# A change to a kernel

A Trainium2 kernel in raw Bass. Each change is traced through the code before it is run; then its result is given, and at the end why.

## The inputs

From the reference program:

~~~python
kernel_name = 'mk_macaron_d1_jaxref_r8_9af496'
~~~

The reference program's inputs, by name, type and shape:

~~~text
L0_attn_x: float32 [16, 256, 128]
L0_attn_W_in: float32 [256, 128]
L0_attn_conv_w: float32 [128, 1, 5]
L0_attn_conv_b: float32 [128]
L0_attn_a_param: float32 [128]
L0_attn_W_out: float32 [128, 128]
L0_attn_ln_w: float32 [128]
L0_attn_ln_b: float32 [128]
L0_ffn_router_weight: float32 [32, 128]
L0_ffn_router_bias: float32 [32]
L0_ffn_gate_w: float32 [32, 64, 128]
L0_ffn_up_w: float32 [32, 64, 128]
L0_ffn_down_w: float32 [32, 128, 64]
L0_ffn_shared_gate_w: float32 [128, 128]
L0_ffn_shared_up_w: float32 [128, 128]
L0_ffn_shared_down_w: float32 [128, 128]
~~~

## The kernel

This version passes the check below. Parts that the changes do not touch are left out, as marked.

~~~python
from contextlib import ExitStack
import concourse.bass as bass
from concourse import mybir
F32 = mybir.dt.float32
F32R = mybir.dt.float32r
I32 = mybir.dt.int32
ALU = mybir.AluOpType
ACT = mybir.ActivationFunctionType
AX = mybir.AxisListType
P = 128
SEQS, SEQ = 16, 256
BLK = 512
NBLK = SEQS * SEQ // BLK
TT = BLK // P
SB = BLK // SEQ
E, I = 32, 64
NPAIR = E * I // P
NT = NPAIR + 1
NG, PG = 4, E // 4
GTOP, TOP = 2, 4
SCALE = 2.5
K = 5
PADK = K // 2
EPS = 1e-5
FAR, GONE = -2.0e38, -3.0e38
LAG = 3
AHEAD = 4
ORDER = [(1, b) for b in range(AHEAD)] + [f for b in range(NBLK - AHEAD) for f in ((4, b), (1, b + AHEAD))]
ORDER += [(4, b) for b in range(NBLK - AHEAD, NBLK)]
RING = 4
BANKS = 2
NBATCH = 14
EARLY = 2
WARM = 14
BATCHES = (0, NBATCH - 1) + tuple(range(1, NBATCH - 1))
BY_SCALAR = range(3, 6)
LOWS_BEHIND = (6, 7, 8, 9)
LATE = 10
LATE_TILES = (1, 3, 5, 7)
FIRST_LATE_TILE = 13
def lows_by_vector(n):
    return sum(i not in BY_SCALAR for i in range(n))
def pair_tile(q):
    return 4 + 12 * (q // 4) + q % 4
SHARED = 52
def gate_tile(j):
    return pair_tile(j - 1) if j else SHARED
def up_tile(j):
    return gate_tile(j) + (4 if j else 1)
def down_tile(j):
    return gate_tile(j) + (8 if j else 2)
CHUNKS = ((0, 2), (2, 4), (4, 8), (8, 12), (12, 16))
def chunk_of(q):
    return next(c for c, (lo, hi) in enumerate(CHUNKS) if lo <= q < hi)
WIN_G, WIN_V, WOUT, WROUTER = 0, 1, 2, 3
class Steps:
    def __init__(self, engine, sem, base):
        self.engine, self.sem, self.base, self.n = engine, sem, base, 0
    def done(self, instruction):
        instruction.then_inc(self.sem, 1)
        self.n += 1
    def wait(self):
        self.engine.wait_ge(self.sem, self.base + self.n)
def macaron_kernel(nc, x, W_in, conv_w, conv_b, a_param, W_out, ln_w, ln_b, router_w, router_b,
# ... lines 65 to 67 left out
    with ExitStack() as ctx:
        def sb(name, shape, dt=F32):
            return ctx.enter_context(nc.sbuf_tensor(name, shape, dt))
        def psum(name):
            return ctx.enter_context(nc.psum_tensor(name, [P, BLK], F32))
        def sem(name):
            return ctx.enter_context(nc.semaphore(name))
# ... lines 75 to 81 left out
        side_te = side_td[:, :, 0:E]
        raw = sb("raw", [P, NPAIR * 4, P])
        wb = raw[:, :, :].rearrange("p (q c) d -> p q (c d)", q=NPAIR)
        wT_hbm = nc.dram_tensor("wT_hbm", [E, BLK], F32, kind="Internal").ap()
        wt_hi = sb("wt_hi", [P, NBATCH * 4, P], F32R)
        wt_lo = sb("wt_lo", [P, NBATCH * 4, P], F32R)
        ident = sb("ident", [P, P])
        spread = [sb(f"spread{q}", [P, TT, P]) for q in range(EARLY)]
        neg_ident = sb("neg_ident", [P, P], F32R)
        zeros = sb("zeros", [P, P])
# ... lines 92 to 105 left out
        decay = sb("decay", [P, BLK])
        silu_sb = sb("silu_sb", [P, BLK])
        weighted = [sb("weighted0", [P, BLK]), sb("weighted1", [P, BLK])]
        hid = [sb(f"hid{n}", [P, BLK]) for n in range(RING)]
        hid_hi = [sb(f"hid_hi{n}", [P, BLK], F32R) for n in range(RING)]
        hid_lo = [sb(f"hid_lo{n}", [P, BLK], F32R) for n in range(RING)]
        LN = (1, 2, 3, 4)
# ... lines 113 to 122 left out
        def spare(k, b):
            return b % 2 == 1 and (k == 4 or k == 1 and b < AHEAD)
        def hi_of(k, b):
            return spare_xT[0][:, :] if spare(k, b) else xT_hi[k][:, :]
        def lo_of(k, b):
            return spare_xT[1][:, :] if spare(k, b) else xT_lo[k][:, :]
        x_ln = sb("x_ln", [P, TT, P])
        x_res = sb("x_res", [P, TT, P])
# ... lines 131 to 175 left out
        first_var = sem("first_var")
        first_normed = sem("first_normed")
        pool_const = sem("pool_const")
        dve_const = sem("dve_const")
        a_done = sem("a_done")
        w_transposed = sem("w_transposed")
        w_hi_done = sem("w_hi_done")
        w_lo_done = sem("w_lo_done")
        w_rest = sem("w_rest")
        w_lo_copied = sem("w_lo_copied")
        wT_stored = sem("wT_stored")
        early_spread = sem("early_spread")
        early_copied = sem("early_copied")
        wb_loaded = [sem(f"wb_loaded{c}") for c in range(len(CHUNKS))]
        gate_ready = sem("gate_ready")
        up_ready = sem("up_ready")
        silu_done = sem("silu_done")
        weighted_done = sem("weighted_done")
        hid_done = sem("hid_done")
        hid_hi_done = sem("hid_hi_done")
        hid_lo_done = sem("hid_lo_done")
        down_done = sem("down_done")
        ffn_copied = {k: sem(f"ffn_copied{k}") for k in (1, 4)}
        ffn_transposed = {k: sem(f"ffn_transposed{k}") for k in (1, 4)}
        ffn_added = {k: sem(f"ffn_added{k}") for k in (1, 4)}
        ln_stats = {k: sem(f"ln_stats{k}") for k in LN}
        ln_scale = {k: sem(f"ln_scale{k}") for k in LN}
        ln_normed = {k: sem(f"ln_normed{k}") for k in LN}
        xn_transposed = {k: sem(f"xn_transposed{k}") for k in (1, 2, 4)}
        xT_hi_done = {k: sem(f"xT_hi_done{k}") for k in (1, 2, 4)}
        xT_lo_done = {k: sem(f"xT_lo_done{k}") for k in (1, 2, 4)}
        logits_ready = {k: sem(f"logits_ready{k}") for k in (1, 4)}
        logit_silu_done = {k: sem(f"logit_silu_done{k}") for k in (1, 4)}
        route = {k: sem(f"route{k}") for k in (1, 4)}
        route_transposed = {k: sem(f"route_transposed{k}") for k in (1, 4)}
        wT_done = {k: sem(f"wT_done{k}") for k in (1, 4)}
        x_ln_loaded = sem("x_ln_loaded")
# ... lines 213 to 228 left out
        ROUTE = 26
        def at(table, b):
            return [(name, slot, b) for name, slot in table.items()]
        def even(first, last, n=ROUTE):
            return tuple(first + int(i * (last - first) * 2 / (n - 1) + 0.5) / 2 for i in range(n))
        ADD = {"copy ffn 1": 1, "transpose ffn 1": 4, "add ffn 1": 8.5}
        PROJECT = {"stats 2": 1.5, "meanvar 2": 2, "norm 2": 2, "normalise 2": 3, "transpose 2": 9, "xT high 2": 9,
# ... lines 236 to 239 left out
        PREPARE = {"transpose 1": 0, "xT high 1": 1, "xT low 1": 1, "router 1": 2, "silu logits 1": 3,
                   "route 1": even(2, 12), "weights 1": 13}
        MIXER = {"conv": (0, 0, 0, 0, 0.5, 1.5), "y high": 5, "y low": 5, "mixer out": 9, "mixer sum": 12.5,
# ... lines 243 to 245 left out
        OUTPUT = {"copy ffn 4": 2, "transpose ffn 4": 5, "halve ffn": 6, "add ffn 4": 7}
        NEXT = {"stats 1": 13.5, "meanvar 1": 15, "norm 1": 14, "normalise 1": 16}
        BEGIN = [
# ... lines 249 to 253 left out
            [
                ({"copy ffn 1": 2, "transpose ffn 1": 3, "add ffn 1": 5.5}, 0),
                ({"stats 2": 5.5, "meanvar 2": 5.5, "norm 2": 6, "normalise 2": 7, "transpose 2": 10, "xT high 2": 10,
                  "xT low 2": 10, "mixer gate": 11, "tanh gate": 11, "mixer value": 13, "copy value": 13,
                  "add ln_b": 16}, 0),
                ({"conv": (15, 15.5, 16.5, 16.5, None, None)}, 0),
                ({"transpose 1": 0, "xT high 1": 0, "xT low 1": 0, "router 1": 1, "silu logits 1": 3,
                  "route 1": even(2, 12), "weights 1": 14}, 2),
                ({"stats 1": 11, "meanvar 1": 14.5, "norm 1": 14, "normalise 1": 16}, 3),
            ],
            [
                ({"conv": (None, None, None, None, 0, 0), "y high": 0, "y low": 1, "mixer out": 6, "mixer sum": 6.5,
                  "stats 3": 6.5}, 0),
                ({"meanvar 3": 6.5, "norm 3": 7, "normalise 3": 8, "scale 3": 8, "x2": 9, "stats 4": 13,
# ... lines 268 to 275 left out
            [
                ({"transpose 4": 0, "xT high 4": 0, "xT low 4": 0.5, "router 4": 2, "silu logits 4": 4,
                  "route 4": even(2.5, 12.5), "weights 4": 15}, 0),
                ({"conv": (0, 0, 0, 0.5, 1.5, 2.5), "y high": 3, "y low": 3, "mixer out": 6, "mixer sum": 8,
                  "stats 3": 12}, 1),
                ({"copy ffn 1": 1, "transpose ffn 1": 4, "add ffn 1": 3.5}, 2),
# ... lines 282 to 284 left out
        END = [
            [
                ({"conv": (0.5, 1, 1.5, 2.5, 3.5, 4.5), "y high": 5, "y low": 4, "mixer out": 7, "mixer sum": 7.5,
                  "stats 3": 8.5}, 5),
                ({"meanvar 3": 10, "norm 3": 10, "normalise 3": 11, "scale 3": 11, "x2": 12, "stats 4": 14,
# ... lines 290 to 297 left out
            [
                ({"conv": (0, 0, 0.5, 0.5, 2.5, 3.5), "y high": 5, "y low": 5, "mixer out": 7, "mixer sum": 8,
                  "stats 3": 8.5}, 6),
                ({"meanvar 3": 10, "norm 3": 10, "normalise 3": 12, "scale 3": 12, "x2": 12, "stats 4": 14,
# ... lines 302 to 308 left out
                  "route 4": even(2.5, 12), "weights 4": 14}, 6),
                ({"copy ffn 4": 2, "transpose ffn 4": 5, "halve ffn": 5, "add ffn 4": 9}, 4),
                ({"stats 2": 0.5, "meanvar 2": 2, "norm 2": 0, "normalise 2": 2, "transpose 2": 9, "xT high 2": 9,
                  "xT low 2": 8.5, "mixer gate": 10, "tanh gate": 10, "mixer value": 11, "copy value": 12,
                  "add ln_b": 12}, 7),
                ({"conv": (13, 13.5, 14, 14.5, 15, 15.5), "y high": 16, "y low": 16}, 7),
            ],
            [
                ({"mixer out": 1, "mixer sum": 0.5, "stats 3": 1, "meanvar 3": 1, "norm 3": 1, "normalise 3": 2,
                  "scale 3": 2, "x2": 3, "stats 4": 4, "meanvar 4": 5, "norm 4": 5, "normalise 4": 7,
                  "transpose 4": 8, "xT high 4": 9, "xT low 4": 9, "router 4": 10, "silu logits 4": 11,
                  "route 4": even(10, 14), "weights 4": 15}, 7),
                ({"copy ffn 4": 1, "transpose ffn 4": 3, "halve ffn": 6, "add ffn 4": 6}, 5),
            ],
            [
                ({"copy ffn 4": 2, "transpose ffn 4": 7, "halve ffn": 7, "add ffn 4": 13}, 6),
            ],
        ]
        def steps_beside(k, b):
            u = ORDER.index((k, b))
            if u < len(BEGIN):
                return [step for table, block in BEGIN[u] for step in at(table, block)]
            if u >= len(ORDER) - len(END):
                return [step for table, block in END[u - len(ORDER)] for step in at(table, block)]
            if k == 1:
                return at(MIXER, b - 2) + at(ROUTE4, b - 3) + at(OUTPUT, b - 4) + at(NEXT, b + 1)
            return at(NORM4, b + 1) + at(PROJECT, b + 2) + at(ADD, b + 3) + at(PREPARE, b + 4)
        def due(steps, name, slot):
            return [b for step, when, b in steps if step == name and when == slot]
        def parts_due(steps, name, slot):
            return [(part, b) for step, when, b in steps if step == name
                    for part, part_slot in enumerate(when) if part_slot == slot]
        LOGITS_READ = 2
        MIX = K + 1
        block = ctx.enter_context(nc.Block())
        setup_banks = 2 * [gate_ps[0], gate_ps[1], mixed] + [gate_ps[1], up_ps[1], mixed, down_ps] + 4 * [mixed]
        rest_banks = {3: up_ps[0], 4: up_ps[1], 5: down_ps}
        early_bank = [side, routed]
        first_logits = up_ps[1][:, :].rearrange("p (t d) -> p t d", t=TT)[:, :, 0:E]
        def setup_bank(n):
            return setup_banks[n][:, :]
        def rest_bank(n):
            return rest_banks[n][:, :]
        def batch(t, i):
            return t[:, 4 * BATCHES[i]:4 * BATCHES[i] + 4, :].rearrange("p n c -> p (n c)")
        def first_tile(k, b):
            return ORDER.index((k, b)) * NT
        def first_pair(k, b):
            return ORDER.index((k, b)) * NPAIR
        FIRST_LOW_ON_VECTOR = len(ORDER) * NT - 2
        last_bank = [side, mixed]
        @block.sync
        def _(sp):
            def load_x_ln(b):
                if b > 0:
                    sp.wait_ge(ln_normed[1], b)
                sp.dma_start(x_ln[:, :, :], x_blk[b]).then_inc(x_ln_loaded, 16)
            def load_x_res(b):
                if b > 0:
                    sp.wait_ge(ffn_added[1], b)
                sp.dma_start(x_res[:, :, :], x_blk[b]).then_inc(x_res_loaded, 16)
            def broadcast_weights(k, b):
                u = ORDER.index((k, b))
                sp.wait_ge(wT_done[k], b + 1)
                if u > 0:
                    for c, loaded in enumerate(wb_loaded):
                        if c > 0 or u > 1:
                            sp.wait_ge(loaded, (u if c else u - 1) * 32)
                sp.dma_start(wT_hbm.rearrange("e (t p) -> (e t) p", t=TT), wT[k][:, :]).then_inc(wT_stored, 16)
                sp.wait_ge(wT_stored, u * 16 + 16)
                for c, (lo, hi) in enumerate(CHUNKS):
                    if u == 0 and hi == EARLY:
                        continue
                    if u == 0:
                        sp.wait_ge(w_transposed, min(hi + 1, NBATCH))
                        sp.wait_ge(w_rest, max(min(hi + 1, BY_SCALAR[-1] + 1) - BY_SCALAR[0], 1))
                    else:
                        sp.wait_ge(weighted_done, (u - 1) * NPAIR + hi)
                    for half in range(2):
                        rows = wT_hbm.rearrange("(q h) t -> h q t", h=2)[half, lo:hi, :]
                        sp.dma_start(wb[half * I:half * I + I, lo:hi, :], rows.partition_broadcast(I))\
                          .then_inc(wb_loaded[c], 16)
            def store(b):
                sp.wait_ge(ffn_added[4], b + 1)
                sp.dma_start(out_blk[b], x3[:, :, :]).then_inc(x3_free, 16)
            load_x_ln(0)
            sp.dma_start(raw[:, WIN_G:WOUT, :], W_in.rearrange("(n p) h -> p n h", p=P))\
              .then_inc(raw_loaded[0], 16)
            sp.dma_start(raw[:, WOUT, :], W_out).then_inc(raw_loaded[0], 16)
            sp.wait_ge(dve_const, 1)
            sp.dma_start(raw[0:E, WROUTER, :], router_w).then_inc(raw_loaded[0], 16)
            for n, w in enumerate((sh_gate, sh_up, sh_down)):
                sp.dma_start(raw[:, 52 + n, :], w).then_inc(raw_loaded[NBATCH - 1], 16)
            gate_v = gate_w.rearrange("e i h -> (e i) h").rearrange("(n p) h -> p n h", p=P)
            up_v = up_w.rearrange("e i h -> (e i) h").rearrange("(n p) h -> p n h", p=P)
            down_v = down_w.rearrange("e h i -> h e i")
            for q in range(4):
                for n, (tile, view) in enumerate(((gate_tile, gate_v), (up_tile, up_v))):
                    sp.dma_start(raw[:, tile(4 * q + 1):tile(4 * q + 1) + 4, :], view[:, 4 * q:4 * q + 4, :])\
                      .then_inc(raw_loaded[1 + 3 * q + n], 16)
                dst = raw[:, down_tile(4 * q + 1):down_tile(4 * q + 1) + 4, :]
                sp.dma_start(dst.rearrange("p n (e i) -> p (n e) i", e=2), down_v[:, 8 * q:8 * q + 8, :])\
                  .then_inc(raw_loaded[3 + 3 * q], 16)
                if q == 1:
# ... lines 413 to 415 left out
            for u, (k, m) in enumerate(ORDER):
                if k == 1 and m < AHEAD:
                    if m > 0:
                        load_x_res(m)
# ... lines 420 to 426 left out
                        load_x_ln(m + AHEAD + 1)
                elif m > NBLK - AHEAD:
                    store(m - 1)
                if u + 1 < len(ORDER):
                    broadcast_weights(*ORDER[u + 1])
            for half in range(2):
                sp.wait_ge(ffn_added[4], NBLK + half)
                rows = slice(2 * half, 2 * half + 2)
                sp.dma_start(out_blk[NBLK - 1][:, rows, :], x3[:, rows, :]).then_inc(x3_free, 16)
            sp.wait_ge(x3_free, 16 + 16 * (NBLK + 1))
        @block.gpsimd
        def _(pool):
            def hidden_low(k, b, j):
                n = first_tile(k, b) + j
                s = n % RING
                pool.wait_ge(hid_hi_done, n + 1)
                nc.gpsimd.tensor_tensor(hid_lo[s][:, :], hid[s][:, :], hid_hi[s][:, :].bitcast(F32), ALU.subtract)\
                  .then_inc(hid_lo_done, 1)
            def norm_scale(k, b):
                st = Steps(pool, ln_scale[k], b * 4)
                pool.wait_ge(ln_stats[k], b * 2 + 2)
                st.done(nc.gpsimd.tensor_tensor(neg_mean[k][:, :], zeros[:, 0:TT], meanvar[k][:, :, 0],
                                                ALU.subtract))
                st.done(nc.gpsimd.tensor_tensor(var_eps[k][:, :], meanvar[k][:, :, 1], eps[:, :], ALU.add))
                st.wait()
                st.done(nc.gpsimd.tensor_tensor(rstd[k][:, :], var_eps[k][:, :], neg_half[:, :], ALU.pow))
                st.wait()
                st.done(nc.gpsimd.tensor_tensor(shift[k][:, :], neg_mean[k][:, :], rstd[k][:, :], ALU.mult))
            def output_add(b):
                pool.wait_ge(halved_done, b + 1)
                pool.wait_ge(x3_free, 16 + b * 16)
                nc.gpsimd.tensor_tensor(x3[:, :, :], ffn_half[:, :, :], x2[b % 3][:, :, :], ALU.add)\
                  .then_inc(ffn_added[4], 1)
            def unit(k, m):
                steps = steps_beside(k, m)
                for j in range(NT):
                    for b in due(steps, "norm 3", j):
                        norm_scale(3, b)
                    for b in due(steps, "scale 3", j):
                        pool.wait_ge(ln_normed[3], b + 1)
                        nc.gpsimd.tensor_tensor(scaled[:, :, :], normed[3][:, :, :],
                                                lnw_b[:, :].unsqueeze(1).broadcast_to([P, TT, P]), ALU.mult)\
                          .then_inc(scaled_done, 1)
                    for b in due(steps, "x2", j):
                        pool.wait_ge(x1_b_done, b + 1)
                        pool.wait_ge(scaled_done, b + 1)
                        if b >= 3:
                            pool.wait_ge(ffn_added[4], b - 2)
                        nc.gpsimd.tensor_tensor(x2[b % 3][:, :, :], scaled[:, :, :], x1_b[:, :, :], ALU.add)\
                          .then_inc(x2_done, 1)
                    for b in due(steps, "add ffn 4", j):
                        output_add(b)
                    for b in due(steps, "norm 4", j):
                        norm_scale(4, b)
                    for b in due(steps, "norm 2", j):
                        norm_scale(2, b)
                    for b in due(steps, "add ln_b", j):
                        bc = lnb_b[:, :].unsqueeze(1).broadcast_to([P, TT, P])
                        if b > 0:
                            pool.wait_ge(x2_done, b)
                        nc.gpsimd.tensor_tensor(x1_b[:, :, :], x1[b % 2][:, :, :], bc, ALU.add).then_inc(x1_b_done, 1)
                    for b in due(steps, "y low", j):
                        pool.wait_ge(y_hi_done, b + 1)
                        nc.gpsimd.tensor_tensor(y_lo[:, :], y[:, :], y_hi[:, :].bitcast(F32),
                                                ALU.subtract).then_inc(y_lo_done, 1)
                    for b in due(steps, "norm 1", j):
                        norm_scale(1, b)
                    if first_tile(k, m) + j < FIRST_LOW_ON_VECTOR:
                        hidden_low(k, m, j)
            const = Steps(pool, pool_const, 0)
            nc.gpsimd.memset(x3[:, 0, 0:1], 0.0).then_inc(x3_free, 16)
            const.done(nc.gpsimd.memset(zeros[:, :], 0.0))
            const.done(nc.gpsimd.memset(neg_half[:, :], -0.5))
            const.done(nc.gpsimd.memset(eps[:, :], EPS))
            const.wait()
            const.done(nc.gpsimd.affine_select(out=ident[:, :], in_=zeros[:, :], fill=1.0,
                                               compare_op=ALU.not_equal, base=0,
                                               pattern=[[-1, P]], channel_multiplier=1))
            assert const.n == 4
            pool.wait_ge(first_var, 1)
            nc.gpsimd.tensor_tensor(rstd[1][:, :], var_eps[1][:, :], neg_half[:, :], ALU.pow).then_inc(ln_scale[1], 4)
            const.done(nc.gpsimd.affine_select(
                out=beat_at[:, :, :], in_=zeros[:, 0:NG * NG].rearrange("p (g h) -> p g h", g=NG),
                fill=1e-37, compare_op=ALU.is_gt, base=0, pattern=[[1, NG], [-1, NG]], channel_multiplier=0))
            for q in range(EARLY):
                for t in range(TT):
                    const.done(nc.gpsimd.affine_select(
                        out=spread[q][:, t, :].rearrange("p (h i) -> p h i", h=2),
                        in_=zeros[:, :].rearrange("p (h i) -> p h i", h=2), fill=1.0, compare_op=ALU.not_equal,
                        base=-2 * TT * q - t, pattern=[[-TT, 2], [0, I]], channel_multiplier=1))
            assert const.n == 5 + EARLY * TT
            pool.wait_ge(vec_loaded, 16 * 2)
            for k, m in ORDER:
                unit(k, m)
        @block.scalar
        def _(act):
            def weight_high(i):
                act.wait_ge(w_transposed, i + 1)
                nc.scalar.activation(batch(wt_hi, i), setup_bank(i), ACT.Copy).then_inc(w_hi_done, 1)
            def weight_low(i):
                act.wait_ge(w_rest, i - BY_SCALAR[0] + 1)
                nc.scalar.activation(batch(wt_lo, i), rest_bank(i), ACT.Copy).then_inc(w_lo_copied, 1)
            def silu_tile(k, b, j):
                n = first_tile(k, b) + j
                act.wait_ge(gate_ready, n + 1)
                if j == 0 and n > 0:
                    act.wait_ge(hid_done, n - NT + 1)
                bank = gate_ps[n % BANKS]
                nc.scalar.activation(bank[:, :] if j else silu_sb[:, :], bank[:, :], ACT.Silu).then_inc(silu_done, 1)
            def hidden_high(k, b, j):
                n = first_tile(k, b) + j
                s = n % RING
                act.wait_ge(hid_done, n + 1)
                if n >= RING:
                    act.wait_ge(down_done, n - RING + 1)
                nc.scalar.activation(hid_hi[s][:, :], hid[s][:, :], ACT.Copy).then_inc(hid_hi_done, 1)
            def ffn_copy(k, b):
                act.wait_ge(down_done, first_tile(k, b) + NT)
                nc.scalar.activation(ffn_sb[k][:, :], down_ps[:, :], ACT.Copy).then_inc(ffn_copied[k], 1)
            def halve_ffn(b):
                act.wait_ge(ffn_transposed[4], b + 1)
                if b > 0:
                    act.wait_ge(ffn_added[4], b)
                nc.scalar.activation(ffn_half[:, :, :], side_td, ACT.Copy, scale=0.5).then_inc(halved_done, 1)
            def xT_high(k, b):
                act.wait_ge(xn_transposed[k], b + 1)
                nc.scalar.activation(hi_of(k, b), side[:, :], ACT.Copy).then_inc(xT_hi_done[k], 1)
            def silu_logits(k, b):
                act.wait_ge(route[k], b * ROUTE + 2)
                nc.scalar.activation(logit_silu[:, :, :], logit[:, :, :], ACT.Silu)\
                  .then_inc(logit_silu_done[k], 1)
            def wT_copy(k, b):
                act.wait_ge(route_transposed[k], b + 1)
                u = ORDER.index((k, b))
                if u > 0:
                    act.wait_ge(wT_stored, u * 16)
                nc.scalar.activation(wT[k][:, :], side[:, 0:P], ACT.Copy).then_inc(wT_done[k], 1)
            def normalise(k, b, src):
                act.wait_ge(ln_scale[k], b * 4 + 4)
                if k == 2 and b > 0:
                    act.wait_ge(res_done, b)
                for t in range(TT):
                    last = nc.scalar.activation(normed[k][:, t, :], src[:, t, :], ACT.Identity,
                                                bias=shift[k][:, t:t + 1], scale=rstd[k][:, t:t + 1])
                last.then_inc(ln_normed[k], 1)
            def unit(k, m, before):
                steps = steps_beside(k, m)
                for j in range(NT):
                    if before is not None or j > 0:
                        silu_tile(k, m, j)
                    if before is None and j - 1 in LATE_TILES:
                        weight_high(LATE + LATE_TILES.index(j - 1))
                    if j == 0:
                        if before is not None:
                            hidden_high(*before, NT - 1)
                    else:
                        hidden_high(k, m, j - 1)
                    for b in due(steps, "normalise 3", j):
# ... lines 585 to 631 left out
            act.wait_ge(pool_const, 1)
            nc.scalar.activation(silu_sb[:, 0:1], zeros[:, 0:1], ACT.Silu)
            act.dma_start(bias_b[:, :], router_b.partition_broadcast(P)).then_inc(bias_loaded, 16)
            act.dma_start(a_raw[:, :], a_param.unsqueeze(1)).then_inc(taps_loaded, 16)
# ... lines 636 to 639 left out
            for i in range(LATE):
# ... lines 641 to 651 left out
                if i == 2:
                    silu_logits(1, 0)
            for q in range(EARLY):
                act.wait_ge(early_spread, q + 1)
                nc.scalar.activation(wb[:, q, :], early_bank[q][:, :], ACT.Copy).then_inc(early_copied, 1)
            for u, (k, m) in enumerate(ORDER):
                unit(k, m, ORDER[u - 1] if u else None)
            hidden_high(4, NBLK - 1, NT - 1)
            act.wait_ge(down_done, len(ORDER) * NT)
            for half in range(2):
                cols = slice(half * SEQ, half * SEQ + SEQ)
                nc.scalar.activation(ffn_sb[4][:, cols], down_ps[:, cols], ACT.Copy).then_inc(ffn_copied[4], 1)
        @block.vector
        def _(dve):
            V = nc.vector
            def weight_low(i):
                dve.wait_ge(w_hi_done, i + 1)
                V.tensor_tensor(batch(wt_lo, i), setup_bank(i), batch(wt_hi, i).bitcast(F32),
                                ALU.subtract).then_inc(w_lo_done, 1)
            def weigh_tile(k, b, j):
                n = first_tile(k, b) + j
                dve.wait_ge(silu_done, n + 1)
                u = n // NT
                if u == 0 and j <= EARLY:
                    dve.wait_ge(early_copied, j)
                else:
                    dve.wait_ge(wb_loaded[chunk_of(j - 1)], u * 32 if j <= EARLY else u * 32 + 32)
                V.tensor_tensor(weighted[j % 2][:, :], gate_ps[n % BANKS][:, :], wb[:, j - 1, :], ALU.mult)\
                 .then_inc(weighted_done, 1)
            def hidden_tile(k, b, j):
                n = first_tile(k, b) + j
                dve.wait_ge(up_ready, n + 1)
                if j:
                    dve.wait_ge(weighted_done, first_pair(k, b) + j)
                else:
                    dve.wait_ge(silu_done, n + 1)
                if n >= RING:
                    dve.wait_ge(hid_lo_done, n - RING + 1)
                factor = weighted[j % 2] if j else silu_sb
                V.tensor_tensor(hid[n % RING][:, :], factor[:, :], up_ps[n % BANKS][:, :], ALU.mult)\
                 .then_inc(hid_done, 1)
            def last_hidden_low(n):
                s = n % RING
                dve.wait_ge(hid_hi_done, n + 1)
                if n == FIRST_LOW_ON_VECTOR:
                    dve.wait_ge(hid_lo_done, n)
                V.tensor_tensor(hid_lo[s][:, :], hid[s][:, :], hid_hi[s][:, :].bitcast(F32), ALU.subtract)\
                 .then_inc(hid_lo_done, 1)
            def norm_stats(k, src):
                for t in range(TT):
                    last = V.bn_stats(stats[k][:, t, :], src[:, t, :])
                last.then_inc(ln_stats[k], 1)
            def norm_meanvar(k, b):
                dve.wait_ge(ln_stats[k], b * 2 + 1)
                V.memset(hold[:, k:k + 1], 0.0)
                for t in range(TT):
                    last = V.bn_aggr(meanvar[k][:, t, :], stats[k][:, t, :])
                last.then_inc(ln_stats[k], 1)
            def xT_low(k, b):
                dve.wait_ge(xT_hi_done[k], b + 1)
                V.tensor_tensor(lo_of(k, b), side[:, :], hi_of(k, b).bitcast(F32), ALU.subtract)\
                 .then_inc(xT_lo_done[k], 1)
            def by_group(t):
                return t[:, :, :].rearrange("p t (g c) -> p t g c", g=NG)
            def per_group(t):
                return t[:, :].rearrange("p (t g) -> p t g", t=TT)
            def over_group(t):
                return per_group(t).unsqueeze(3).broadcast_to([P, TT, NG, PG])
            def route_step(k, b, st, n):
                logits = first_logits if (k, b) == ORDER[0] else side_te
                if n == 0:
                    dve.wait_ge(logits_ready[k], b + 1)
                    return st.done(V.tensor_scalar(tiny[:, :, :], logits, -1e-9, 1e-8, ALU.is_ge, ALU.mult))
                if n == 3:
                    dve.wait_ge(logit_silu_done[k], b + 1)
# ... lines 727 to 731 left out
                elif n == 3:
                    st.done(V.tensor_tensor(score[:, :, :], logit_silu[:, :, :], logit_inv[:, :, :], ALU.mult))
                elif n == 4:
                    st.done(V.tensor_tensor(biased[:, :, :], score[:, :, :],
                                            bias_b[:, :].unsqueeze(1).broadcast_to([P, TT, E]), ALU.add))
                elif n == 5:
                    st.done(V.tensor_reduce(per_group(best1), by_group(biased), AX.X, ALU.max))
                elif n == 6:
                    st.done(V.tensor_tensor(by_group(is_best), by_group(biased), over_group(best1), ALU.is_equal))
                elif n == 7:
                    st.done(V.scalar_tensor_tensor(others[:, :, :], is_best[:, :, :], FAR, biased[:, :, :],
                                                   ALU.mult, ALU.add))
                elif n == 8:
                    st.done(V.tensor_reduce(per_group(n_best), by_group(is_best), AX.X, ALU.add))
                elif n == 9:
                    st.done(V.tensor_reduce(per_group(best_other), by_group(others), AX.X, ALU.max))
                elif n == 10:
                    st.done(V.tensor_scalar(far_single[:, :], n_best[:, :], 1.5, FAR, ALU.is_lt, ALU.mult))
                elif n == 11:
                    st.done(V.tensor_tensor(best1_tied[:, :], far_single[:, :], best1[:, :], ALU.add))
                elif n == 12:
                    st.done(V.tensor_tensor(best2[:, :], best1_tied[:, :], best_other[:, :], ALU.max))
                elif n == 13:
                    st.done(V.tensor_tensor(gsum[:, :, :].rearrange("p t g -> p (t g)"), best1[:, :], best2[:, :],
# ... lines 756 to 767 left out
                elif n == 17:
                    st.done(V.tensor_scalar(gmask[:, :], grank[:, :], float(GTOP), -1.0, ALU.is_lt, ALU.mult))
                elif n == 18:
                    st.done(V.tensor_tensor(
# ... lines 772 to 774 left out
                elif n == 19:
                    V.memset(hold[:, 5:6], 0.0)
                    for t in range(TT):
                        last = V.max(top8[:, t, :], masked[:, t, 0:E])
                    st.done(last)
                elif n == 20:
# ... lines 781 to 786 left out
                elif n == 22:
                    st.done(V.scalar_tensor_tensor(chosen[:, :, 0:E], replaced[:, :, 0:E], (FAR + GONE) / 2,
                                                   score[:, :, :], ALU.is_lt, ALU.mult))
                elif n == 23:
                    st.done(V.tensor_reduce(wsum[:, :], chosen[:, :, :], AX.X, ALU.add))
# ... lines 792 to 798 left out
            def conv_tap(i, st, t):
                src = val_pad[:, :, t:t + SEQ]
                if t == 1:
                    dve.wait_ge(first_tap_done, i + 1)
                else:
                    st.wait()
                st.done(V.scalar_tensor_tensor(conv, src, taps_half[:, t:t + 1], conv, ALU.mult, ALU.add))
            def gate_value(i, st):
                dve.wait_ge(mix_gate_done, i + 1)
                st.wait()
                st.done(V.scalar_tensor_tensor(conv, gate_t[:, :].rearrange("p (s t) -> p s t", s=SB), 1.0, conv,
                                               ALU.add, ALU.mult))
            def recur(i, st):
                st.wait()
                if i > 0:
                    dve.wait_ge(y_lo_done, i)
                st.done(V.tensor_tensor_scan(y[:, :], decay[:, :], mixed[:, :], 0.0, ALU.mult, ALU.add))
                assert st.n == MIX
            def chain_at(sem, b, length, part):
                st = Steps(dve, sem, b * length)
                st.n = part
                return st
# ... lines 821 to 864 left out
            def constants():
                dve.wait_ge(taps_loaded, 16 * 3)
                const.done(V.tensor_scalar(taps_half[:, :], taps[:, :], 0.5, None, ALU.mult))
                const.done(V.tensor_scalar(cbias_half[:, :], cbias[:, :], 0.5, None, ALU.mult))
                dve.wait_ge(a_done, 1)
                const.wait()
                const.done(V.tensor_scalar(decay[:, :], ones[:, :], a_tanh[:, 0:1], None, ALU.mult))
                const.wait()
                const.done(V.memset(decay[:, :].rearrange("p (s t) -> p s t", s=SB)[:, :, 0:1], 0.0))
                const.wait()
            def unit(k, m):
                steps = steps_beside(k, m)
                for j in range(NT):
                    if j > 0:
                        weigh_tile(k, m, j)
                    beside(j, steps)
                    if (k, m) == ORDER[0] and j - 1 in LATE_TILES:
                        weight_low(LATE + LATE_TILES.index(j - 1))
                    hidden_tile(k, m, j)
                    if first_tile(k, m) + j > FIRST_LOW_ON_VECTOR:
                        last_hidden_low(first_tile(k, m) + j - 1)
                    if (k, m) == ORDER[0] and j == 0:
                        for n in LOWS_BEHIND[2:]:
                            weight_low(n)
# ... lines 889 to 895 left out
            dve.wait_ge(pool_const, 4)
            const.done(V.tensor_scalar(neg_ident[:, :], ident[:, :], -1.0, None, ALU.mult))
            dve.wait_ge(x_ln_loaded, 16)
            norm_stats(1, x_ln)
            norm_meanvar(1, 0)
            dve.wait_ge(ln_stats[1], 2)
            V.tensor_scalar(var_eps[1][:, :], meanvar[1][:, :, 1], EPS, None, ALU.add).then_inc(first_var, 1)
            dve.wait_ge(ln_scale[1], 4)
            for t in range(TT):
                V.tensor_scalar(normed[1][:, t, :], x_ln[:, t, :], meanvar[1][:, t, 0:1], rstd[1][:, t:t + 1],
                                ALU.subtract, ALU.mult).then_inc(first_normed if t < TT - 1 else ln_normed[1], 1)
            weight_low(0)
            xT_low(1, 0)
# ... lines 909 to 920 left out
            for k, m in ORDER:
                unit(k, m)
            last_hidden_low(len(ORDER) * NT - 1)
            dve.wait_ge(x3_free, 16 + (NBLK - 1) * 16)
            for half in range(2):
# ... lines 926 to 928 left out
                V.scalar_tensor_tensor(x3[:, rows, :], last_td[:, rows, :], 0.5, x2[(NBLK - 1) % 3][:, rows, :],
                                       ALU.mult, ALU.add).then_inc(ffn_added[4], 1)
        @block.tensor
        def _(pe):
            def product(dst, w, moving_hi, moving_lo, w_lo, start, stop):
                nc.tensor.matmul(dst, w, moving_hi, start=start, stop=False)
                nc.tensor.matmul(dst, w, moving_lo, start=False, stop=False)
                return nc.tensor.matmul(dst, w_lo, moving_hi, start=False, stop=stop)
            def weights_rest(n):
                pe.wait_ge(w_hi_done, n + 1)
                for t in range(4):
                    tile = min(4 * BATCHES[n] + t, down_tile(0))
                    nc.tensor.matmul(rest_bank(n)[:, t * P:(t + 1) * P], raw[:, tile, :], ident[:, :],
                                     is_transpose=True, start=t == 0, stop=False)
                nc.tensor.matmul(rest_bank(n), neg_ident[:, :],
                                 batch(wt_hi, n), start=False, stop=True).then_inc(w_rest, 1)
# ... lines 945 to 947 left out
                if n in (3, 4, 5):
                    pe.wait_ge(w_lo_done, lows_by_vector(n - 2))
                elif n == 6:
                    pe.wait_ge(w_hi_done, 5)
                elif n == 7:
                    pe.wait_ge(w_lo_copied, 2)
                elif n == 8:
                    pe.wait_ge(w_hi_done, 6)
                elif n == 9:
                    pe.wait_ge(w_lo_copied, 3)
                elif n >= LATE:
                    pe.wait_ge(w_lo_done, lows_by_vector(n))
                for t in range(4):
                    last = nc.tensor.transpose(setup_bank(n)[:, t * P:(t + 1) * P],
                                               raw[:, min(4 * b + t, down_tile(0)), :], ident[:, :])
                last.then_inc(w_transposed, 1)
            def bank_free(n):
                before = n - BANKS
                if before >= 0 and before % NT == 0:
                    pe.wait_ge(silu_done, before + 1)
                elif before >= 0:
                    pe.wait_ge(weighted_done, before // NT * NPAIR + before % NT)
            def up_tiles(k, b, j):
                n = first_tile(k, b) + j
                s = n % BANKS
                g, u = gate_tile(j), up_tile(j)
                bank_free(n)
                product(gate_ps[s][:, :], wt_hi[:, g, :], hi_of(k, b), lo_of(k, b), wt_lo[:, g, :],
                        True, True).then_inc(gate_ready, 1)
                if n >= BANKS:
                    pe.wait_ge(hid_done, n - BANKS + 1)
                product(up_ps[s][:, :], wt_hi[:, u, :], hi_of(k, b), lo_of(k, b), wt_lo[:, u, :],
                        True, True).then_inc(up_ready, 1)
            def down(k, b, j):
                n = first_tile(k, b) + j
                s = n % RING
                w = down_tile(j)
                if j == 0 and n > 0:
                    before = ORDER[n // NT - 1]
                    pe.wait_ge(ffn_copied[before[0]], before[1] + 1)
                pe.wait_ge(hid_hi_done, n + 1)
                nc.tensor.matmul(down_ps[:, :], wt_hi[:, w, :], hid_hi[s][:, :], start=(j == 0), stop=False)
                nc.tensor.matmul(down_ps[:, :], wt_lo[:, w, :], hid_hi[s][:, :], start=False, stop=False)
                pe.wait_ge(hid_lo_done, n + 1)
                nc.tensor.matmul(down_ps[:, :], wt_hi[:, w, :], hid_lo[s][:, :], start=False,
                                 stop=(j == NT - 1)).then_inc(down_done, 1)
            def transpose4(src, done):
                for t in range(TT):
                    last = nc.tensor.transpose(side[:, t * P:(t + 1) * P], src(t), ident[:, :])
                last.then_inc(done, 1)
            def transpose_norm(k, b):
                pe.wait_ge(ln_normed[k], b + 1)
                transpose4(lambda t: normed[k][:, t, :], xn_transposed[k])
            def transpose_ffn(k, b):
                pe.wait_ge(ffn_copied[k], b + 1)
                transpose4(lambda t: ffn_sb[k][:, t * P:(t + 1) * P], ffn_transposed[k])
            def router(k, b):
                pe.wait_ge(xT_lo_done[k], b + 1)
                w_hi, w_lo = wt_hi[:, WROUTER, 0:E], wt_lo[:, WROUTER, 0:E]
                for t in range(TT):
                    rows = slice(t * P, (t + 1) * P)
                    x_hi, x_lo = hi_of(k, b)[:, rows], lo_of(k, b)[:, rows]
                    nc.tensor.matmul(side_te[:, t, :], x_hi, w_hi, start=True, stop=False)
                    nc.tensor.matmul(side_te[:, t, :], x_hi, w_lo, start=False, stop=False)
                    last = nc.tensor.matmul(side_te[:, t, :], x_lo, w_hi, start=False, stop=True)
                last.then_inc(logits_ready[k], 1)
# ... lines 1014 to 1026 left out
            def transpose_route(k, b):
                pe.wait_ge(route[k], b * ROUTE + ROUTE)
                nc.tensor.transpose(side[:, 0:P], w_tok[:, :, :].rearrange("p e t -> p (e t)"), ident[:, :])\
                  .then_inc(route_transposed[k], 1)
            def mixer_out(b):
                for t in range(TT):
                    rows = slice(t * P, (t + 1) * P)
                    nc.tensor.matmul(side[:, rows], y_hi[:, rows], wt_hi[:, WOUT, :], start=True, stop=False)
                    nc.tensor.matmul(side[:, rows], y_hi[:, rows], wt_lo[:, WOUT, :], start=False, stop=False)
                    last = nc.tensor.matmul(side[:, rows], y_lo[:, rows], wt_hi[:, WOUT, :],
                                            start=False, stop=True)
                last.then_inc(mix_out_ready, 1)
            def unit(k, m, before, side_read):
                steps = steps_beside(k, m)
                pe.wait_ge(xT_lo_done[k], m + 1)
                for j in range(NT):
                    if before is None and j == 9:
                        pe.wait_ge(w_lo_done, lows_by_vector(LATE + 1))
                    if before is None and j == FIRST_LATE_TILE:
                        pe.wait_ge(w_lo_done, lows_by_vector(NBATCH))
                    if before is not None or j > 0:
                        up_tiles(k, m, j)
                    if before is None and j in LATE_TILES:
                        weights(LATE + LATE_TILES.index(j))
                    if j < LAG and before is not None:
                        down(*before, NT - LAG + j)
                    if j == LAG + 1:
                        if before is None:
                            pe.wait_ge(w_lo_done, lows_by_vector(LATE))
                        down(k, m, 0)
# ... lines 1057 to 1125 left out
            for i in range(3, LATE):
# ... lines 1127 to 1135 left out
                if i == 8:
# ... lines 1137 to 1139 left out
                    up_tiles(1, 0, 0)
            pe.wait_ge(pool_const, 5 + EARLY * TT)
            pe.wait_ge(wT_done[1], 1)
            for q in range(EARLY):
# ... lines 1144 to 1161 left out
_INS = ["L0_attn_x", "L0_attn_W_in", "L0_attn_conv_w", "L0_attn_conv_b", "L0_attn_a_param", "L0_attn_W_out",
        "L0_attn_ln_w", "L0_attn_ln_b", "L0_ffn_router_weight", "L0_ffn_router_bias", "L0_ffn_gate_w",
        "L0_ffn_up_w", "L0_ffn_down_w", "L0_ffn_shared_gate_w", "L0_ffn_shared_up_w", "L0_ffn_shared_down_w"]
def kernel(**inputs):
# ... lines 1166 to 1170 left out
    for name in _INS:
        a = np.ascontiguousarray(inputs[name])
        arrays[f"in_{name}"] = a
        args.append(nc.dram_tensor(f"in_{name}", a.shape, mybir.dt.from_np(a.dtype), kind="ExternalInput").ap())
    shape = arrays["in_L0_attn_x"].shape
    out = nc.dram_tensor("out_x", shape, F32, kind="ExternalOutput").ap()
# ... lines 1177 to 1180 left out
~~~

## The check

Each version is built for the chip and then run in the instruction-level simulator with its race detector on. The run must end, and the outputs must be finite and agree with the reference within bounds. A version can fail by a data race, a semaphore race, a deadlock, NaN or inf, wrong values, a read of memory that it has not written, or a refusal by the build. The simulator fills memory that was never written with NaN and refuses most reads of bytes that still belong to an earlier tile.

## Change 1, to the kernel above

~~~diff
--- before.py
+++ after.py
@@ -36,6 +36,7 @@
 BY_SCALAR = range(3, 6)
 LOWS_BEHIND = (6, 7, 8, 9)
 LATE = 10
+BY_POOL = {14: (10, 12, 14)}
 LATE_TILES = (1, 3, 5, 7)
 FIRST_LATE_TILE = 13
 def lows_by_vector(n):
@@ -324,6 +325,10 @@
                 ({"copy ffn 4": 2, "transpose ffn 4": 7, "halve ffn": 7, "add ffn 4": 13}, 6),
             ],
         ]
+        def by_pool(n):
+            return n % NT in BY_POOL.get(n // NT, ())
+        def last_by_pool(n):
+            return max((i for i in range(n) if by_pool(i)), default=None)
         def steps_beside(k, b):
             u = ORDER.index((k, b))
             if u < len(BEGIN):
@@ -442,6 +447,13 @@
                 pool.wait_ge(hid_hi_done, n + 1)
                 nc.gpsimd.tensor_tensor(hid_lo[s][:, :], hid[s][:, :], hid_hi[s][:, :].bitcast(F32), ALU.subtract)\
                   .then_inc(hid_lo_done, 1)
+            def weigh_tile(k, b, j):
+                n = first_tile(k, b) + j
+                pool.wait_ge(silu_done, n + 1)
+                pool.wait_ge(wb_loaded[chunk_of(j - 1)], n // NT * 32 if j <= EARLY else n // NT * 32 + 32)
+                pool.wait_ge(hid_done, n - 1)
+                nc.gpsimd.tensor_tensor(weighted[j % 2][:, :], silu_sb[:, :], wb[:, j - 1, :], ALU.mult)\
+                  .then_inc(weighted_done, 1)
             def norm_scale(k, b):
                 st = Steps(pool, ln_scale[k], b * 4)
                 pool.wait_ge(ln_stats[k], b * 2 + 2)
@@ -491,6 +503,8 @@
                                                 ALU.subtract).then_inc(y_lo_done, 1)
                     for b in due(steps, "norm 1", j):
                         norm_scale(1, b)
+                    if j + 1 < NT and by_pool(first_tile(k, m) + j + 1):
+                        weigh_tile(k, m, j + 1)
                     if first_tile(k, m) + j < FIRST_LOW_ON_VECTOR:
                         hidden_low(k, m, j)
             const = Steps(pool, pool_const, 0)
@@ -531,8 +545,14 @@
                 act.wait_ge(gate_ready, n + 1)
                 if j == 0 and n > 0:
                     act.wait_ge(hid_done, n - NT + 1)
+                if (j == 0 or by_pool(n)) and last_by_pool(n) is not None:
+                    i = last_by_pool(n)
+                    act.wait_ge(weighted_done, i // NT * NPAIR + i % NT)
+                if by_pool(n):
+                    act.wait_ge(hid_done, n - j + 1)
                 bank = gate_ps[n % BANKS]
-                nc.scalar.activation(bank[:, :] if j else silu_sb[:, :], bank[:, :], ACT.Silu).then_inc(silu_done, 1)
+                nc.scalar.activation(silu_sb[:, :] if j == 0 or by_pool(n) else bank[:, :], bank[:, :],
+                                     ACT.Silu).then_inc(silu_done, 1)
             def hidden_high(k, b, j):
                 n = first_tile(k, b) + j
                 s = n % RING
@@ -670,6 +690,8 @@
                                 ALU.subtract).then_inc(w_lo_done, 1)
             def weigh_tile(k, b, j):
                 n = first_tile(k, b) + j
+                if by_pool(n):
+                    return
                 dve.wait_ge(silu_done, n + 1)
                 u = n // NT
                 if u == 0 and j <= EARLY:
@@ -963,7 +985,7 @@
                 last.then_inc(w_transposed, 1)
             def bank_free(n):
                 before = n - BANKS
-                if before >= 0 and before % NT == 0:
+                if before >= 0 and (before % NT == 0 or by_pool(before)):
                     pe.wait_ge(silu_done, before + 1)
                 elif before >= 0:
                     pe.wait_ge(weighted_done, before // NT * NPAIR + before % NT)
~~~

### Trace

1. Hunks in order.
- `BY_POOL = {14: (10, 12, 14)}`: tiles 10, 12 and 14 of unit 14 are selected.
- `by_pool`, `last_by_pool`: host-side helpers on the tile number n.
- GpSimd `weigh_tile`: reads `silu_sb` and `wb[:, j-1, :]`, writes `weighted[j % 2]`, increments `weighted_done`; it waits on `silu_done`, `wb_loaded` and `hid_done`.
- GpSimd `unit`: calls it for tile j+1 at slot j, before `hidden_low` of j.
- ScalarE `silu_tile`: for these tiles writes `silu_sb` rather than the gate bank, with new waits on `weighted_done` and `hid_done`.
- VectorE `weigh_tile`: returns early for these tiles.
- TensorE `bank_free`: for such a tile, waits on `silu_done` rather than `weighted_done`.

2. Numbers. NT = 17, NPAIR = 16, and `ORDER` has 16 units. Unit 14 is (4, 6), since the last four entries are (4,4) to (4,7). Its tiles are n = 238 + j, so the moved ones are n = 248, 250, 252. `first_pair` is 224. `FIRST_LOW_ON_VECTOR` is 270, so GpSimd still does every `hidden_low` of this unit.

3. Operand legality. GpSimd cannot access PSUM. The moved multiply takes `silu_sb`, `wb` and `weighted`, all SBUF F32 of 512 columns per partition. ScalarE reads the PSUM bank and writes SBUF. This closes: no operand is illegal.

4. Does `silu_sb` get overwritten while it is needed? For tile 10, ScalarE waits `hid_done >= 248 - 10 + 1 = 239`, so hidden tile 0 (n = 238), which reads `silu_sb` as `factor`, is done. `last_by_pool(248)` is None, so there is no further wait. For tile 12, `i = 248` gives `weighted_done >= 14*16 + 10 = 234`; for tile 14 it gives 236. At j = 0 of unit 15 it gives 238. Can 234 be reached without GpSimd's tile 10? VectorE's eleventh multiply follows `hidden_tile(10)`, which itself waits for 234, so nine VectorE increments in this unit make at most 233. The same reasoning covers 236 and 238. `silu_sb` is protected.

5. Does `weighted[0]` get overwritten too early? GpSimd tile 10 waits `hid_done >= 247`, so n = 246 (tile 8), the last reader of `weighted[0]`, is complete. VectorE's next write to it is tile 16, behind its wait `silu_done >= 255`: silu 16 on ScalarE comes after `hidden_high(14)`, which waited for hidden tile 14. Tiles 12 and 14 follow hidden tiles 10 and 12 in the same way. No overwrite hazard follows here.

6. Gate banks. `bank_free(250)` has before = 248, a moved tile, so it waits `silu_done >= 249`. Silu is then the only reader of that bank and writes SBUF. `up_ps` still waits on `hid_done`. The moved tiles' own banks are safe.

7. Deadlock? GpSimd at slot 9 waits for silu of tile 10 before `hidden_low(9)`. Silu 10 follows `hidden_high(8)` on ScalarE, which needs hidden 8 and `down_done` of tile 4. Gate 10 needs `weighted_done` of tile 8; its up half needs hidden 8. With LAG 3 the down products ahead of these are several tiles older, whose lows GpSimd has already issued. Nothing there needs low 9. For tile 12 the extra `weighted_done >= 234` needs GpSimd's tile 10, issued at slot 9. No cycle appears in the printed lines; parts of the TensorE and ScalarE `unit` are left out.

8. `weighted_done` now has two incrementing engines. Is GpSimd's tile 10 ordered after VectorE's tile 9? VectorE's queue runs hidden 8 (n = 246), multiply 9, `beside`, hidden 9, skip, hidden 10. GpSimd's multiply 10 waits for three things:
- `silu_done >= 249`. ScalarE's chain is silu 9, `hidden_high(8)`, silu 10, and asks only for hidden 8. Gate 10 asks for `weighted_done >= 232`, tile 8.
- `wb_loaded` of chunk 3, for this unit's weights, says nothing of multiply 9.
- `pool.wait_ge(hid_done, n - 1)` is 247, meaning tiles through n = 246. Hidden 9 is n = 247, whose completion would require 248.
GpSimd's own preceding `hidden_low(8)` waits `hid_hi_done` of tile 8. So nothing orders multiply 9's completion before multiply 10's increment.

9. Which waits can be confused? After tile 8 the count is 232. Two unordered increments come next: VectorE's 9 and GpSimd's 10.
- `hidden_tile(9)` waits `weighted_done >= 224 + 9 = 233`. Either increment meets it. If GpSimd's does, `weighted[1]` may be read before multiply 9 has landed; the Trainium skill's Vector engine page warns that queue order alone does not make a same-engine read after write safe.
- `bank_free(249)` has before = 247, an ordinary tile, and waits `weighted_done >= 14*16 + 9 = 233`.
Can the later pairs repeat this? GpSimd 12 waits `hid_done >= 249`, tile 10 done, while VectorE 11 is issued only after hidden 10; wait 235 is ambiguous likewise. GpSimd 14 against VectorE 13 makes 237 ambiguous.

10. Does duration remove it? VectorE's 512-column multiply is likely shorter than GpSimd's (the Trainium skill's GPSIMD page puts two-input work at about half the rate), and its inputs come earlier. The values would therefore probably come out right in one run. That is timing and no semaphore edge. In contrast, `last_hidden_low` carries `dve.wait_ge(hid_lo_done, n)` where a counter changes engines; `weigh_tile` on GpSimd has no such handover from VectorE.

11. Other `weighted_done` readers. The SP waits for unit 14 end at 2, 4, 8, 12, 16. Count 12 needs both 11 and 12, since VectorE's 13 follows hidden 12; 16 needs all. These close.

12. Forecast. Buffer reuse and progress are guarded, but the shared counter is not. The first fault met is the wait for 233, which increments from two unordered engines can meet; 235 and 237 repeat it. The gate-bank overwrite is a possible consequence at 235 and 237 and ranks second. A semaphore race is expected.

Verdict before the run: it fails with a semaphore race (chance of passing: 12 in 100).

### Result

The version failed with a semaphore race.

~~~text
SemaphoreRace: Pool (I-1331) increments semaphore 138:weighted_done from 233 to 234 and is not ordered after DVE (I-6442)'s wait for it >= 233, which can be met by DVE (I-6437) (incremented it to 233) and also by this update: on hardware the wait may pass after either.
~~~

## Trying a fix

Steps 8 and 9 found this: DVE's wait for 233 on `weighted_done` is `hidden_tile(9)`, and Pool's 233-to-234 increment is tile 10's multiply. One wait in Pool's `weigh_tile` for VectorE's preceding multiply orders it, and likewise tiles 12 and 14 (waits 235, 237).

~~~diff
--- before.py
+++ after.py
@@ -453,4 +453,5 @@
                 pool.wait_ge(wb_loaded[chunk_of(j - 1)], n // NT * 32 if j <= EARLY else n // NT * 32 + 32)
                 pool.wait_ge(hid_done, n - 1)
+                pool.wait_ge(weighted_done, n // NT * NPAIR + j - 1)
                 nc.gpsimd.tensor_tensor(weighted[j % 2][:, :], silu_sb[:, :], wb[:, j - 1, :], ALU.mult)\
                   .then_inc(weighted_done, 1)
~~~

Pool now waits for 233, 235 and 237, so its increments follow those counted by both `hidden_tile` and `bank_free`. VectorE's next multiplies already follow the waits for 234, 236 and 238. The new wait could only add a cycle, but multiply 9 needs silu 9 and follows hidden 8, which Pool's multiply already awaits. A fault resting on left-out lines remains the main risk. Chance of passing: 90 in 100.

The patched version passed the check.

The pass confirms that the added wait orders all three moved multiplies and leaves no deadlock in the simulator; the patched version was not run on a chip. The patch cures the fault by a real edge. The moved multiplies stay on GpSimd, and what is given up is the overlap of each with VectorE's preceding multiply. The printed lines show no further place to mend.

## Why change 1 failed

The rule comes from the message and the semantics of a wait for at least a count: an increment that the wait did not count but that can also meet it must be ordered after that wait, or after the increments that it counted. Before the change VectorE alone incremented `weighted_done`, so its own order supplied this.

Chip harm is unclear (not run). An early count would let `bank_free(251)` or `bank_free(253)` release a gate bank still being read; before `bank_free(249)` TensorE has already waited for `xT_lo_done[4]`, which VectorE raises after multiply 9. For the reported pair, multiply 9 follows hidden 8 directly, and its inputs are all prerequisites of multiply 10, so an overtake looks unlikely.

The trace in hindsight. Step 8 decided it, and step 9 turned the missing order into an ambiguous count.

Step 9's stale-read consequence is weaker than it sounds. The printed `"xT low 4": 9` likely puts a VectorE instruction between multiply 9 and hidden 9, and the Trainium skill's Vector engine page gives one intervening op as enough in what was measured. In the patched version the gate-bank fault is closed too: GpSimd's increments follow multiplies 11 and 13, so the counts that `bank_free(251)` and `bank_free(253)` await imply that VectorE has finished with the bank.

Step 7 rested partly on left-out lines. The first run reported the shared counter at tile 9 alone; the later pairs were not reported, nor was the bank overwrite. The passing run bears out that no cycle blocks the kernel.

To carry over. When some increments of a counting semaphore move to another engine, check that each new increment is ordered after every earlier wait that it can also meet, or after the increments which that wait counts; otherwise the count no longer tells which instruction finished.
